# A change to a kernel

A Trainium2 kernel in raw Bass. Each change is traced through the code before it is run; then its result is given, and at the end why.

## The inputs

From the reference program:

~~~python
kernel_name = 'mk_xattn_ffn_d2_seqx_r8_957b13'
~~~

The reference program's inputs, by name, type and shape:

~~~text
x: float32 [4, 256, 256]
ctx_1024: float32 [4, 256, 128]
fside_BxSx2_0: float32 [4, 256, 2]
L0_xattn_Wq: float32 [256, 256]
L0_xattn_Wkv: float32 [128, 512]
L0_xattn_Wout: float32 [256, 256]
L0_xattn_bout: float32 [256]
L0_ffn_router_weight: float32 [16, 256]
L0_ffn_e_bias: float32 [16]
L0_ffn_w_up: float32 [16, 256, 128]
L0_ffn_w_down: float32 [16, 128, 256]
L0_ffn_shared_up: float32 [256, 512]
L0_ffn_shared_down: float32 [512, 256]
L1_xattn_Wq: float32 [256, 256]
L1_xattn_bq: float32 [256]
L1_xattn_Wk: float32 [128, 256]
L1_xattn_bk: float32 [256]
L1_xattn_Wv: float32 [128, 256]
L1_xattn_bv: float32 [256]
L1_xattn_Wkv_dca: float32 [128, 512]
L1_xattn_bkv_dca: float32 [512]
L1_xattn_qn_w: float32 [16]
L1_xattn_qn_b: float32 [16]
L1_xattn_kn_w: float32 [16]
L1_xattn_kn_b: float32 [16]
L1_xattn_kn_dca_w: float32 [16]
L1_xattn_kn_dca_b: float32 [16]
L1_xattn_Wo: float32 [256, 256]
L1_xattn_bo: float32 [256]
L1_ffn_gate_w: float32 [60, 256]
L1_ffn_shared_gate_w: float32 [1, 256]
L1_ffn_w13: float32 [60, 352, 256]
L1_ffn_w2: float32 [60, 256, 176]
L1_ffn_se_gate_up_w: float32 [1408, 256]
L1_ffn_se_down_w: float32 [256, 704]
~~~

## The kernel

This version passes the check below. Parts that the changes do not touch are left out, as marked.

~~~python
from contextlib import ExitStack
import numpy as np
import concourse.bass as bass
from concourse import mybir
from concourse.alu_op_type import AluOpType as ALU
ACT = mybir.ActivationFunctionType
F32 = mybir.dt.float32
BF16 = mybir.dt.bfloat16
U32 = mybir.dt.uint32
AX_X = mybir.AxisListType.X
P = 128
D = 256
KD = D // P
B = 4
S = 256
T = B * S
NT = T // P
QT = S // P
CD = 128
G = 8
# ... lines 21 to 24 left out
MAIN = S - DCA
# ... lines 26 to 37 left out
        self.rows = PARTS * self.hd
# ... lines 39 to 41 left out
        self.scale = scale
# ... lines 43 to 50 left out
    def __init__(self, eng, sem, base=0):
        self.eng, self.sem, self.base, self.n = eng, sem, base, 0
    def link(self, ins):
        self.n += 1
        ins.then_inc(self.sem, 1)
        self.eng.wait_ge(self.sem, self.base + self.n)
# ... lines 57 to 60 left out
    def sb(self, name, shape, dt=F32, ctx=None):
        return (ctx or self.ctx).enter_context(self.nc.sbuf_tensor(name, shape, dt))
    def sem(self, name, ctx=None):
        s = (ctx or self.ctx).enter_context(self.nc.semaphore(name))
        if ctx is not None:
            self.stage_sems.append(s)
        return s
# ... lines 68 to 81 left out
def layernorm_vector(nc, dve, chain, m, eps, root_in, root_out, xn_ready, stats_ready=False):
# ... lines 83 to 87 left out
        ins = nc.vector.bn_aggr(m.mv[:, i, :], m.bn[:, i, :])
    chain.link(ins)
    rsqrt_vector(nc, dve, chain, m.mv[:, :, 1], eps, [m.rstd[:, j, :] for j in range(4)], root_in, root_out)
    for i in range(NT):
        nc.vector.tensor_scalar(m.xn[:, i, :], m.xs[:, i, :], m.mv[:, i, 0:1], m.rstd[:, 2, i:i + 1],
                                ALU.subtract, ALU.mult).then_inc(xn_ready, 1)
# ... lines 94 to 98 left out
        ins = nc.tensor.transpose(m.ps[:, bank, c * P:(c + 1) * P], src[:, c * P:(c + 1) * P], m.ident[:])
# ... lines 100 to 102 left out
        ins = nc.scalar.activation(dst[:, c, i * P:(i + 1) * P], m.ps[:, bank, c * P:(c + 1) * P], ACT.Identity,
                                   bias=bias[:, c:c + 1])
# ... lines 105 to 108 left out
def matmul_tile(nc, out, xT, i, w, bias=None, ones=None):
    for c in range(KD):
        ins = nc.tensor.matmul(out, xT[:, c, i * P:(i + 1) * P], w[:, c, :], start=(c == 0),
                               stop=(c == KD - 1 and bias is None))
    if bias is not None:
        ins = nc.tensor.matmul(out, ones, bias, start=False, stop=True)
# ... lines 115 to 129 left out
        ins = nc.tensor.transpose(m.ps[:, SPLIT_BANKS[s % SB], j * P:(j + 1) * P],
                                  tile[:, 4 * th + j, half * P:(half + 1) * P], m.ident[:])
# ... lines 132 to 134 left out
    for part, rows in enumerate(Q_ROWS if src == "q" else K_ROWS):
# ... lines 136 to 138 left out
def prep_l0(nc, m, io, block, ctx):
    lay = L0
    def sem(n):
        return m.sem("p0_" + n, ctx)
# ... lines 143 to 157 left out
    ps = m.ps
# ... lines 159 to 161 left out
    def _(sp):
        sp.dma_start(m.xs[:], io["x"].rearrange("b (i p) d -> p (b i) d", p=P)).then_inc(ld_x, 16)
# ... lines 164 to 190 left out
    def _(pe):
# ... lines 192 to 204 left out
        for i in range(NT + 1):
# ... lines 206 to 216 left out
            if i >= 1:
# ... lines 218 to 221 left out
                matmul_tile(nc, ps[:, 4 + t % 2, 0:D], m.xT, t, wq).then_inc(q_ps, 1)
# ... lines 223 to 264 left out
    def _(act):
# ... lines 266 to 273 left out
        for i in range(NT):
# ... lines 275 to 279 left out
            transposed_copy(nc, m, i, 2 + i % 2, m.xT).then_inc(xt_ready, 1)
# ... lines 281 to 303 left out
def split_scalar(nc, act, m, splits, split_ps, part_dma, hi_ready, rest_ready, mid_ready):
    def high(s):
# ... lines 306 to 308 left out
        nc.scalar.copy(m.part[:, s % SB, 0, :], m.ps[:, SPLIT_BANKS[s % SB], :]).then_inc(hi_ready, 1)
    high(splits[0])
    for s in splits:
# ... lines 312 to 314 left out
        nc.scalar.copy(m.part[:, s % SB, 1, :], m.rest[:, s % SB, :]).then_inc(mid_ready, 1)
# ... lines 316 to 338 left out
def load_side(eng, m, lay, dst, src, loaded, u, b):
    bt, g = u // lay.groups, u % lay.groups
    GT, hd = G // lay.row_tiles, lay.hd
    for k in range(lay.row_tiles):
        row, dims = k * P // 2, (g * G + k * GT) * hd
# ... lines 344 to 353 left out
def load_ones(pool, m, io, lay, ks):
    for b in range(UNIT_BUFS[lay.name]):
        for k in range(lay.row_tiles):
            row = k * P // 2
            pool.dma_start(ks[row + lay.rows:row + lay.krows, b, :, :],
                           io[lay.name + "_ones"][:, 0:G // lay.row_tiles, :]).then_inc(m.ones_ld[lay.name], 16)
def attention(nc, m, lay, io, block, w_dram, b_dram, v_bias=None):
    U, GR, R, SH, W, hd = lay.units, lay.groups, lay.rows, lay.shifts, lay.vw, lay.hd
    cuts = ((0, S),) if SH == 1 else ((0, MAIN), (MAIN, S))
    v = m.v0 if lay is L0 else m.v1
    ps = m.ps
    CT = 4 // SH
# ... lines 366 to 372 left out
    GT = G // RT
    with ExitStack() as ctx:
        def sem(n):
            return m.sem(lay.name + "a_" + n, ctx)
# ... lines 377 to 427 left out
        def _(pool):
            nc.gpsimd.memset(zero_row, 0.0).then_inc(zero_row_set, 1)
            def normalise(c):
# ... lines 431 to 449 left out
                if SH == 2:
                    pool.wait_ge(weighted, c + 1)
                    parts = ctxv[:, c % 2, :, :, :].rearrange("p q (n s) e -> p q n s e", s=SH)
# ... lines 453 to 460 left out
        def _(pe):
            turned = [0]
            maxed = [0]
            def scores(n, k):
# ... lines 465 to 473 left out
                _, row, col = lay.place(i, k)
# ... lines 475 to 492 left out
            def shifted_scores(n):
# ... lines 494 to 499 left out
                for kt in range(QT):
                    for k in range(2):
                        _, row, col = lay.place(i, k)
# ... lines 503 to 506 left out
            def values(c):
# ... lines 508 to 510 left out
                for kt in range(QT):
                    for j in range(CT):
                        n, k = CT // 2 * c + j % (CT // 2), j // (CT // 2)
                        head = n // UP % GR * G + lay.place(n % UP, k)[0]
                        row = j * P // CT
# ... lines 516 to 540 left out
            def projected(i):
# ... lines 542 to 546 left out
                matmul_tile(nc, ps[:, out_bank(i) + 1, 0:D], m.xT, i, ow).then_inc(out_ps, 1)
# ... lines 548 to 580 left out
        def _(dve):
# ... lines 582 to 613 left out
            def added(i):
                bank = NT // 2 + 1 if i == NT - 1 else 1
                dve.wait_ge(out_ps, i + 1)
                nc.vector.tensor_tensor(m.xs[:, i, :], m.xs[:, i, :], ps[:, bank, 0:D], ALU.add).then_inc(out_used, 1)
# ... lines 618 to 640 left out
        def _(act):
# ... lines 642 to 647 left out
            def exponentials(n):
# ... lines 649 to 651 left out
                nc.scalar.activation(prob[:, n % PROBS, :, :, :].rearrange("p h k q -> p (h k q)"),
                                     ps[:, 2 + 2 * (n % 2):4 + 2 * (n % 2), :].rearrange("p b n -> p (b n)"),
                                     ACT.Exp, scale=lay.scale).then_inc(t_exp, 1)
            def copied_sums(gi):
# ... lines 656 to 658 left out
                nc.scalar.copy(sumsT[:, gi % 2, :], ps[:, 6, :]).then_inc(sums_copied, 1)
# ... lines 660 to 687 left out
HT = T // 2
GRP, GSZ = 4, 4
def route_and_experts_l0(nc, m, io):
    with ExitStack() as ctx:
        def sem(n):
            return m.sem("r0_" + n, ctx)
        def sb(n, shape, dt=F32):
            return m.sb("r0_" + n, [P] + shape, dt, ctx)
# ... lines 696 to 706 left out
        sup, sdown, ysh = sb("sup", [SH0, KD, I0]), sb("sdown", [SH0, D]), sb("ysh", [4, D])
        relu, hid = sb("relu", [2, HT]), sb("hid", [2, HT])
        up_ps, relu_done, hid_done, down_ps, y_copied, added = (sem(n) for n in (
# ... lines 710 to 726 left out
        ps = m.ps
        block = ctx.enter_context(nc.Block())
        @block.sync
        def _(sp):
# ... lines 731 to 741 left out
            sp.dma_start(m.qw[:, 0:KD, :], io["L1_xattn_Wq"].rearrange("(c p) n -> p c n", p=P)).then_inc(q_ld, 16)
            sp.dma_start(m.qw[:, KD, :], io["L1_xattn_bq"].partition_broadcast(P)).then_inc(q_ld, 16)
# ... lines 744 to 755 left out
        def _(pe):
# ... lines 757 to 766 left out
            def outputs(n):
                half, e = n // SH0, n % SH0
                pe.wait_ge(hid_done, n + 1)
                for t in range(4):
                    if half and e == 0:
                        pe.wait_ge(y_copied, t + 1)
                    ins = nc.tensor.matmul(ps[:, 2 + t, 0:D], hid[:, n % 2, t * P:(t + 1) * P], sdown[:, e, :],
                                           start=(e == 0), stop=(e == SH0 - 1))
                ins.then_inc(down_ps, 1)
# ... lines 776 to 802 left out
            def routed_outputs(n, slot, half, first):
                pe.wait_ge(e_hid_done, n + 1)
                for t in range(4):
                    if first:
                        pe.wait_ge(y_copied, NT)
# ... lines 808 to 843 left out
        def _(pool):
# ... lines 845 to 856 left out
            def add_half(half):
                for t in range(4):
                    pool.wait_ge(y_copied, 4 * half + t + 1)
                    i = 4 * half + t
                    nc.gpsimd.tensor_tensor(m.xs[:, i, :], m.xs[:, i, :], ysh[:, t, :], ALU.add).then_inc(added, 1)
            for n in range(2 * SH0):
# ... lines 863 to 865 left out
                nc.gpsimd.tensor_tensor(hid[:, n % 2, :], relu[:, n % 2, :], relu[:, n % 2, :], ALU.mult
                                        ).then_inc(hid_done, 1)
# ... lines 868 to 881 left out
        def _(act):
            layernorm_scalar(nc, act, m, root_in, root_out)
            for i in range(NT):
                act.wait_ge(xt_ps, i + 1)
                transposed_copy(nc, m, i, i % 2, m.xT).then_inc(xt_ready, 1)
# ... lines 887 to 895 left out
            def copy_half(half):
                act.wait_ge(down_ps, SH0 * (half + 1))
                for t in range(4):
                    if half:
                        act.wait_ge(added, t + 1)
                    nc.scalar.copy(ysh[:, t, :], ps[:, 2 + t, 0:D]).then_inc(y_copied, 1)
            for n in range(2 * SH0):
                act.wait_ge(up_ps, n + 1)
                if n >= 2:
                    act.wait_ge(hid_done, n - 1)
# ... lines 906 to 950 left out
        def _(dve):
# ... lines 952 to 987 left out
            v.tensor_tensor(m.comb[:, :, 0:E0], biased[:], bcast(den[:], 2, E0), ALU.mult).then_inc(comb_ready, 1)
            dve.wait_ge(comb_ready, 1)
            dve.wait_ge(added, NT)
# ... lines 991 to 1038 left out
            def body(g, first, last):
                for k in range(4):
                    n = 4 * g + k
                    for t in range(4):
                        i = 4 * (k % 2) + t
                        dve.wait_ge(e_down_ps, 16 * g + 4 * k + t + 1)
                        nc.vector.scalar_tensor_tensor(
                            m.xs[:, i, :], m.ps[:, 2 + t, 0:D], m.comb[:, i, 2 * g + k // 2:2 * g + k // 2 + 1], m.xs[:, i, :],
                            ALU.mult, ALU.add).then_inc(e_added, 1)
# ... lines 1048 to 1059 left out
        ins = matmul_tile(nc, m.ps[:, bank, i * n:(i + 1) * n], m.xT, i, w)
# ... lines 1061 to 1063 left out
        ins = nc.vector.max(top8[:, i, :], values[:, i, :])
    link(ins)
    for i in range(NT):
        ins = nc.vector.max_index(idx8[:, i, :], top8[:, i, :], values[:, i, :])
# ... lines 1068 to 1074 left out
NORM_W, NORM_B = (0, 2, 4), (1, 3, 5)
QN, KN, KDN = range(3)
HH = NT // 2 * L1.heads
# ... lines 1078 to 1085 left out
        ins = nc.tensor.transpose(m.ps[:, SPLIT1_BANKS[s], j * P:(j + 1) * P],
                                  tile[:, 4 * th + j, half * P:(half + 1) * P], m.ident[:])
    return ins
def split1_high(nc, m, s):
    for lo, hi, which in key_groups(s in K_SPLITS):
        ins = nc.scalar.activation(by_batch(m.part[:, s % SB, 0, :])[:, :, lo:hi],
                                   by_batch(m.ps[:, SPLIT1_BANKS[s], :])[:, :, lo:hi], ACT.Identity,
                                   bias=m.norm_T[:, NORM_B[which]:NORM_B[which] + 1],
                                   scale=m.norm_T[:, NORM_W[which]:NORM_W[which] + 1])
# ... lines 1095 to 1097 left out
        ins = nc.vector.scalar_tensor_tensor(by_batch(m.rest[:, s % SB, :])[:, :, lo:hi],
                                             by_batch(m.ps[:, SPLIT1_BANKS[s], :])[:, :, lo:hi],
                                             m.norm_T[:, NORM_W[which]:NORM_W[which] + 1],
                                             by_batch(m.part[:, s % SB, 0, :])[:, :, lo:hi], ALU.mult, ALU.subtract)
# ... lines 1102 to 1104 left out
        ins = nc.scalar.activation(by_batch(m.part[:, s % SB, 1, :])[:, :, lo:hi],
                                   by_batch(m.rest[:, s % SB, :])[:, :, lo:hi], ACT.Identity,
                                   bias=m.norm_T[:, NORM_B[which]:NORM_B[which] + 1])
# ... lines 1108 to 1110 left out
        ins = nc.vector.scalar_tensor_tensor(by_batch(m.part[:, s % SB, 2, :])[:, :, lo:hi],
                                             by_batch(m.rest[:, s % SB, :])[:, :, lo:hi],
                                             m.norm_T[:, NORM_B[which]:NORM_B[which] + 1],
                                             by_batch(m.part[:, s % SB, 1, :])[:, :, lo:hi], ALU.add, ALU.subtract)
# ... lines 1115 to 1131 left out
def prep_q1(nc, m, io, block, ctx):
    lay, H, hd = L1, L1.heads, L1.hd
    def sem(n):
        return m.sem("pq_" + n, ctx)
# ... lines 1136 to 1146 left out
    ps = m.ps
# ... lines 1148 to 1170 left out
    def _(pe):
        for i in range(NT + 1):
# ... lines 1173 to 1180 left out
            if i >= 1:
# ... lines 1182 to 1185 left out
                matmul_tile(nc, ps[:, 2 + t % 2, 0:D], m.xT, t, m.qw).then_inc(q_ps, 1)
# ... lines 1187 to 1189 left out
    def _(dve):
        chain = Chain(dve, step)
        link, v = chain.link, nc.vector
# ... lines 1193 to 1197 left out
        def scale_half(th):
            own = slice(th * HH, (th + 1) * HH)
            dve.wait_ge(summed, 4 * th + 4)
            link(v.tensor_scalar(hwork[:, 0, own], hvar[:, 4 * th:4 * th + 4, :].rearrange("p i h -> p (i h)"),
                                 1.0 / hd, 1e-6, ALU.mult, ALU.add))
            rsqrt_vector(nc, dve, chain, hwork[:, 0, own], None, [hwork[:, j, own] for j in range(4)],
                         hroot_in, hroot_out, th + 1)
            tiles = m.q_tm[:, 4 * th:4 * th + 4, :].rearrange("p i (h e) -> p (i h) e", h=H)
            v.tensor_tensor(tiles, tiles, bcast(hwork[:, 2, own], 2, hd), ALU.mult).then_inc(scaled, 1)
# ... lines 1207 to 1209 left out
        def biased(i):
            dve.wait_ge(q_ps, i + 1)
            v.tensor_tensor(m.q_tm[:, i, :], ps[:, 2 + i % 2, 0:D], m.qw[:, KD, :], ALU.add).then_inc(cent, 1)
# ... lines 1213 to 1240 left out
    def _(act):
# ... lines 1242 to 1247 left out
        def roots(th):
            own = slice(th * HH, (th + 1) * HH)
            act.wait_ge(hroot_in, th + 1)
            nc.scalar.activation(hwork[:, 1, own], hwork[:, 3, own], ACT.Sqrt).then_inc(hroot_out, 1)
# ... lines 1252 to 1259 left out
        def copied(i):
            act.wait_ge(xt_ps, i + 1)
            transposed_copy(nc, m, i, 4 + i % 2, m.xT).then_inc(xt_ready, 1)
# ... lines 1263 to 1275 left out
        copied(7)
        square(6)
        square(7)
        roots(1)
        high(2)
        high(3)
# ... lines 1282 to 1288 stand in the diff
BLOCKS = E1 + OVER
FURTHER = OVER // ROUND
EARLY = 12
# ... lines 1292 to 1299 stand in the diff
def ring_loads(b):
    q, counts = b // 2, 0
    for p in range(q % (RING // 2), q + 1, RING // 2):
        counts += 32 if 2 * p < E1 else 64
    return counts
def load_weights(eng, m, io, b):
    w13, w2, s = ring_slot(m, b)
    sem = m.ew_loaded[b % RING // 2]
    eng.dma_start(w13[:, s:s + 2, :, :], io["L1_w13"][b:b + 2, :, :].rearrange("a (c p) n -> p a c n", p=P)
                  ).then_inc(sem, 16)
    eng.dma_start(w2[:, s:s + 2, :, :], io["L1_w2"][b:b + 2, :, :].rearrange("a (c p) n -> p a c n", p=HC)
                  ).then_inc(sem, 16)
def load_further(sp, m, io, b):
    for a in (b, b + 1):
        w13, w2, s = ring_slot(m, a)
        o = a - E1
        e = sp.value_load(m.over[0:1, 1 + o:2 + o], min_val=0, max_val=E1 - 1)
        for w, dram, pp in ((w13, "L1_w13", P), (w2, "L1_w2", HC)):
            sp.dma_start(w[:, s, :, :], io[dram][bass.ds(e, 1), :, :].rearrange("a (c p) n -> p (a c) n", p=pp)
                         ).then_inc(m.ew_loaded[b % RING // 2], 16)
def further_blocks(nc, link, m, cmp, over_f, incl):
    v, iota, half = nc.vector, m.iota, OVER // 2
    for a in range(2):
        own = slice(a * half, (a + 1) * half)
        link(v.tensor_tensor(cmp, bcast(incl[:], 1, half), bcast(iota[:, own], 2, E1), ALU.is_le))
# ... lines 1325 to 1329 left out
def fetch_rows(nc, m, b):
    nc.gpsimd.indirect_dma_start(m.xg[:, b % XBUF, :], None, m.x_rows, bass.IndirectOffsetOnAxis(m.row[:, b:b + 1], 0)
                                 ).then_inc(m.x_loaded[b % XBUF], 16)
def route_shared_l1(nc, m, io):
    with ExitStack() as ctx:
        def sem(n):
            return m.sem("r1_" + n, ctx)
        def sb(n, shape, dt=F32, parts=P):
            return m.sb("r1_" + n, [parts] + shape, dt, ctx)
        NC = E1 + 1
        gw, iota = sb("gw", [KD, NC]), m.iota
# ... lines 1341 to 1343 left out
        hot = sb("hot", [TOP1, NT, E1])
        mask_bf = sb("mask_bf", [NT, E1], BF16)
        upper, upper_bf, ones_bf = sb("upper", [P]), sb("upper_bf", [P], BF16), sb("ones_bf", [P], BF16)
        count, marks, extra, incl = sb("count", [E1]), sb("marks", [NT]), sb("extra", [E1]), sb("incl", [E1])
        shift, picked = sb("shift", [E1]), sb("picked", [TOP1, NT])
        slot_of = logit[:, :, 0:E1]
        ones_e = sb("ones_e", [E1])
        dest, turn, blk, low, value = (sb(n, [TOP1, NT]) for n in ("dest", "turn", "blk", "low", "value"))
# ... lines 1352 to 1372 stand in the diff
        def _(sp):
            sp.dma_start(gw[:], io["L1_gates_T"].rearrange("(c p) n -> p c n", p=P)).then_inc(ld, 16)
            sp.dma_start(m.iota[:], io["iota"].partition_broadcast(P)).then_inc(ld, 16)
# ... lines 1376 to 1386 stand in the diff
            for j in range(TOP1):
                sp.dma_start(m.x_rows[j * T:(j + 1) * T, :].rearrange("(i p) d -> p i d", p=P), m.xn[:]
                             ).then_inc(m.x_sent, 16)
            for q in range(PAIRS, RING // 2):
# ... lines 1391 to 1423 stand in the diff
                    for j in range(i + 1):
                        nc.tensor.matmul(ps[:, 7, i * E1:(i + 1) * E1], (upper_bf if j == i else ones_bf)[:],
                                         mask_bf[:, j, :], start=(j == 0), stop=(j == i))
                for j in range(NT):
                    ins = nc.tensor.matmul(ps[:, 6, 0:E1], ones_bf[:], mask_bf[:, j, :],
                                           start=(j == 0), stop=(j == NT - 1))
                ins.then_inc(rank_ps, 1)
            def table(i):
                pe.wait_ge(blk_ready, i + 1)
                for j in range(TOP1):
                    ins = nc.tensor.matmul(ps[:, 6, 0:2 * BLOCKS], at_low[:, i % 2, j, :], at_blk[:, i % 2, j, :],
                                           start=(i == 0 and j == 0), stop=(i == NT - 1 and j == TOP1 - 1))
                ins.then_inc(table_ps, 1)
# ... lines 1437 to 1440 left out
                transpose_tile(nc, m, 4 + i % 2, m.xn[:, i, :]).then_inc(xt_ps, 1)
            pe.wait_ge(xt_ready, NT)
            pe.wait_ge(ld, 80)
            for i in range(NT):
                ins = matmul_tile(nc, ps[:, 6, i * NC:(i + 1) * NC], m.xT, i, gw)
# ... lines 1446 to 1479 stand in the diff
                transposed_copy(nc, m, i, 4 + i % 2, m.xT).then_inc(xt_ready, 1)
            act.wait_ge(logit_ready, 1)
            nc.scalar.activation(m.gate[:], logit[:, :, E1], ACT.Sigmoid).then_inc(gate_ready, 1)
            act.wait_ge(exp_in, 1)
# ... lines 1484 to 1525 stand in the diff
            link, v = chain.link, nc.vector
            layernorm_vector(nc, dve, chain, m, 1e-5, root_in, root_out, xn_ready, True)
# ... lines 1528 to 1533 stand in the diff
            v.tensor_copy(logit[:].rearrange("p i e -> p (i e)"), ps[:, 6, 0:NT * NC]).then_inc(logit_ready, 1)
            dve.wait_ge(logit_ready, 1)
            lg = logit[:, :, 0:E1]
            link(v.tensor_reduce(top[:], lg, AX_X, ALU.max))
            v.tensor_tensor(hot[:, 0, :, :], lg, bcast(top[:], 2, E1), ALU.subtract).then_inc(exp_in, 1)
# ... lines 1539 to 1541 left out
            link(v.tensor_tensor(prob[:], hot[:, 1, :, :], bcast(top[:], 2, E1), ALU.mult))
            top_indices(nc, link, prob, topw, idx8, idxf)
            for j in range(TOP1):
# ... lines 1545 to 1555 left out
            link(v.tensor_tensor_scan(incl[:], ones_e[:], extra[:], 0.0, ALU.mult, ALU.add))
            link(v.tensor_tensor(count[:], incl[:], extra[:], ALU.subtract))
            link(v.tensor_tensor(extra[:], count[:], iota[:, 0:E1], ALU.subtract))
            link(v.tensor_scalar(shift[:], extra[:], float(E1 - 1), float(P), ALU.add, ALU.mult))
            rank = ps[:, 7, 0:NT * E1].rearrange("p (i e) -> p i e", i=NT)
            link(v.tensor_scalar(prob[:], rank, float(P), None, ALU.is_ge))
            link(v.tensor_tensor(slot_of, prob[:], bcast(shift[:], 1, NT), ALU.mult))
            link(v.tensor_tensor(prob[:], slot_of, rank, ALU.add))
            link(v.scalar_tensor_tensor(slot_of, bcast(iota[:, 0:E1], 1, NT), float(P), prob[:], ALU.mult, ALU.add))
            link(v.tensor_tensor(hot[:], hot[:], bcast(slot_of, 1, TOP1), ALU.mult))
            link(v.tensor_reduce(picked[:], hot[:], AX_X, ALU.add))
            link(v.tensor_scalar(value[:], picked[:], 1.0 / P, float(0.5 / P - 0.5), ALU.mult, ALU.add))
# ... lines 1568 to 1570 left out
            v.scalar_tensor_tensor(low[:], blk[:], float(-P), picked[:], ALU.mult, ALU.add).then_inc(slot_ready, 1)
            dve.wait_ge(slot_ready, 1)
            for i in range(NT):
                if i >= 2:
                    dve.wait_ge(table_ps, i - 1)
                v.tensor_tensor(at_low[:, i % 2, :, :], bcast(iota[:], 1, TOP1), bcast(low[:, :, i], 2, P), ALU.is_equal)
                for j in range(TOP1):
                    for a, val in enumerate((value[:, j, i:i + 1], topw[:, i, j:j + 1])):
                        ins = v.tensor_scalar(at_blk[:, i % 2, j, a * BLOCKS:(a + 1) * BLOCKS], iota[:, 0:BLOCKS],
# ... lines 1580 to 1587 stand in the diff
    with ExitStack() as ctx:
        def sem(n):
            return m.sem("f2_" + n, ctx)
        xg, x_loaded = m.xg, m.x_loaded
        xgT = m.sb("f2_xgT", [P, 4, D], ctx=ctx)
        act_g = m.sb("f2_act_g", [P, 2, I1], ctx=ctx)
        hid = m.sb("f2_hid", [P, 2, I1], ctx=ctx)
        hidT = m.sb("f2_hidT", [HC, 2, 2 * P], ctx=ctx)
        yb = m.sb("f2_yb", [P, YBUF, D], ctx=ctx)
        y_sent = [sem(f"y_sent{j}") for j in range(YBUF)]
        xt_ps, xt_done, gu_ps, silu_done, hid_done, ht_ps, ht_done, y_ps, y_done = (sem(n) for n in (
            "xt_ps", "xt_done", "gu_ps", "silu_done", "hid_done", "ht_ps", "ht_done", "y_ps", "y_done"))
        block = ctx.enter_context(nc.Block())
        ps = m.ps
        def all_rounds(eng, run, settled=lambda last: None):
# ... lines 1603 to 1613 left out
        def _(sp):
            def loads(first, last):
                for b in range(max(first, RING), last, 2):
                    sp.wait_ge(y_ps, b - RING + 2)
# ... lines 1618 to 1623 left out
        def _(pool):
            def fetch(b):
                if b >= XBUF:
                    pool.wait_ge(xt_ps, b - XBUF + 1)
                fetch_rows(nc, m, b)
            def send(b):
                pool.wait_ge(y_done, b + 1)
                nc.gpsimd.indirect_dma_start(m.y_rows, bass.IndirectOffsetOnAxis(m.row[:, b:b + 1], 0),
                                             yb[:, b % YBUF, :], None).then_inc(y_sent[b % YBUF], 16)
            def run(first, last):
                for b in range(first, last):
                    if b + FETCH < BLOCKS:
                        fetch(b + FETCH)
                    send(b)
            def settled(last):
                for b in range(last, min(last + FETCH, BLOCKS)):
                    pool.wait_ge(x_loaded[b % XBUF], 16 * (b // XBUF + 1))
                for b in range(last - YBUF, last):
# ... lines 1642 to 1644 left out
        def _(pe):
            def turn_x(b):
# ... lines 1647 to 1649 left out
                for c in range(KD):
                    ins = nc.tensor.transpose(ps[:, 6 + b % 2, c * P:(c + 1) * P], xg[:, b % XBUF, c * P:(c + 1) * P],
                                              m.ident[:])
                ins.then_inc(xt_ps, 1)
            def gate_up(b):
                w13, _, s = ring_slot(m, b)
                if b % 2 == 0:
                    pe.wait_ge(m.ew_loaded[b % RING // 2], ring_loads(b))
                pe.wait_ge(xt_done, b + 1)
                if b >= 2:
                    pe.wait_ge(hid_done, b - 1)
                for c in range(KD):
                    ins = nc.tensor.matmul(ps[:, b % 2, 0:2 * I1], xgT[:, b % 4, c * P:(c + 1) * P], w13[:, s, c, :],
                                           start=(c == 0), stop=(c == KD - 1))
                ins.then_inc(gu_ps, 1)
            def turn_hid(b):
                pe.wait_ge(hid_done, b + 1)
                if b >= 2:
                    pe.wait_ge(ht_done, b - 1)
                for c in range(2):
                    ins = nc.tensor.transpose(ps[0:HC, 2 + b % 2, c * P:(c + 1) * P],
                                              hid[:, b % 2, c * HC:(c + 1) * HC], m.ident[:])
                ins.then_inc(ht_ps, 1)
            def outputs(b):
                _, w2, s = ring_slot(m, b)
                pe.wait_ge(ht_done, b + 1)
                if b >= 2:
                    pe.wait_ge(y_done, b - 1)
                for c in range(2):
                    ins = nc.tensor.matmul(ps[:, 4 + b % 2, 0:D], hidT[:, b % 2, c * P:(c + 1) * P], w2[:, s, c, :],
                                           start=(c == 0), stop=(c == 1))
                ins.then_inc(y_ps, 1)
# ... lines 1682 to 1698 left out
        def _(act):
            def copy_x(b):
                act.wait_ge(xt_ps, b + 1)
                if b >= 4:
                    act.wait_ge(gu_ps, b - 3)
                nc.scalar.copy(xgT[:, b % 4, :], ps[:, 6 + b % 2, 0:D]).then_inc(xt_done, 1)
            def silu(b):
                act.wait_ge(gu_ps, b + 1)
                if b >= 2:
                    act.wait_ge(hid_done, b - 1)
                nc.scalar.activation(act_g[:, b % 2, :], ps[:, b % 2, 0:I1], ACT.Silu).then_inc(silu_done, 1)
            def run(first, last):
# ... lines 1711 to 1715 left out
                for b in range(first, last):
                    act.wait_ge(ht_ps, b + 1)
                    if b >= 2:
                        act.wait_ge(y_ps, b - 1)
                    nc.scalar.copy(hidT[:, b % 2, :], ps[0:HC, 2 + b % 2, 0:2 * P]).then_inc(ht_done, 1)
# ... lines 1721 to 1726 left out
        def _(dve):
            def multiply(b):
                dve.wait_ge(silu_done, b + 1)
                if b >= 2:
                    dve.wait_ge(ht_ps, b - 1)
                nc.vector.tensor_tensor(hid[:, b % 2, :], act_g[:, b % 2, :], ps[:, b % 2, I1:2 * I1], ALU.mult
                                        ).then_inc(hid_done, 1)
            m.clear_sems(dve)
            def run(first, last):
                multiply(first)
                multiply(first + 1)
                for b in range(first, last):
                    if b + 2 < last:
                        multiply(b + 2)
                    dve.wait_ge(y_ps, b + 1)
                    if b >= YBUF:
                        dve.wait_ge(y_sent[b % YBUF], 16 * (b // YBUF))
                    nc.vector.tensor_scalar(yb[:, b % YBUF, :], ps[:, 4 + b % 2, 0:D], m.row_w[:, b:b + 1], None,
                                            ALU.mult).then_inc(y_done, 1)
            all_rounds(dve, run)
def combine_and_store(nc, m, out):
    with ExitStack() as ctx:
        def sem(n):
            return m.sem("cs_" + n, ctx)
# ... lines 1751 to 1757 left out
        def _(sp):
            for i in range(NT):
                sp.dma_start(yt[:, i, :, :], tiles[i]).then_inc(fetched[i], 16)
            for i in range(NT):
                sp.wait_ge(total, i + 1)
                sp.dma_start(out_tiles[i], m.xs[:, i, :]).then_inc(m.stored, 16)
# ... lines 1764 to 1770 left out
        def _(dve):
            link = Chain(dve, step).link
            for i in range(NT):
# ... lines 1774 to 1777 left out
                nc.vector.tensor_tensor(m.xs[:, i, :], m.xs[:, i, :], yt[:, i, 2, :], ALU.add).then_inc(total, 1)
def build(nc, io, out):
    with ExitStack() as ctx:
        m = Mem(nc, ctx)
        m.xs = m.sb("xs", [P, NT, D])
        m.xn = m.sb("xn", [P, NT, D])
        m.xT = m.sb("xT", [P, KD, T])
# ... lines 1785 to 1787 left out
        m.ident = m.sb("ident", [P, P])
# ... lines 1789 to 1791 left out
        m.gate = m.sb("gate", [P, NT])
        m.ew13 = m.sb("ew13", [P, EARLY, KD, 2 * I1])
        m.ew2 = m.sb("ew2", [HC, EARLY, 2, D])
        m.ew_loaded = [m.sem(f"ew_loaded{j}") for j in range(RING // 2)]
        m.x_sent, m.stored = m.sem("x_sent"), m.sem("stored")
# ... lines 1797 to 1799 left out
        m.row, m.row_w = m.sb("row", [P, BLOCKS], U32), m.sb("row_w", [P, BLOCKS])
        m.over = m.sb("over", [1, 1 + OVER], U32)
        m.x_rows = nc.dram_tensor("x_rows", [ROWS + BLOCKS, D], F32, kind="Internal").ap()
        m.y_rows = nc.dram_tensor("y_rows", [ROWS + BLOCKS, D], F32, kind="Internal").ap()
        m.ps = ctx.enter_context(nc.psum_tensor("ps", [P, 8, 512], F32))
        m.stacks = {lay.name: {n: nc.dram_tensor(f"{lay.name}_{n}_stacks", [D, PARTS, T], BF16, kind="Internal").ap()
                               for n in ("q", "k")} for lay in (L0, L1)}
        with ExitStack() as scope:
            m.ctxT = m.sb("ctxT_sb", [CD, T], ctx=scope)
# ... lines 1809 to 1814 left out
            m.norm_T, m.vb_T = m.sb("norm_T", [P, 6], ctx=scope), m.sb("vb_T", [P, KD], ctx=scope)
# ... lines 1816 to 1822 left out
            with ExitStack() as early:
                m.qw = m.sb("qw", [P, KD + 1, D], ctx=early)
                with ExitStack() as layer:
                    m.f0_up = m.sb("f0_up", [P, 2, KD, I0], ctx=layer)
# ... lines 1827 to 1836 left out
        with ExitStack() as scope:
            m.ew13b = m.sb("ew13b", [P, RING - EARLY, KD, 2 * I1], ctx=scope)
            m.ew2b = m.sb("ew2b", [HC, RING - EARLY, 2, D], ctx=scope)
            m.iota = m.sb("iota", [P, P], ctx=scope)
            m.xg = m.sb("xg", [P, XBUF, D], ctx=scope)
# ... lines 1842 to 1846 left out
def host_layout(inputs):
    io = {n: np.ascontiguousarray(a) for n, a in inputs.items()}
    io["ctxT"] = np.ascontiguousarray(np.asarray(io.pop("ctx_1024")).reshape(T, CD).T)
    io["ident"] = np.eye(P, dtype=np.float32)
    io["ones_row"] = np.ones((1, P), np.float32)
    io["l0_ones"] = np.ones((2, G, S), np.float32)
    keys = np.arange(S) < MAIN
    io["l1_ones"] = np.broadcast_to(np.stack([keys, keys, ~keys, ~keys])[:, None, :], (4, G, S)).astype(np.float32)
    io["pmask"] = np.ascontiguousarray(np.stack([keys, ~keys]).astype(np.float32).reshape(2, QT, P).transpose(2, 1, 0))
    io["iota"] = np.arange(P, dtype=np.float32)
    io["later"] = np.tril(np.ones((GRP, GRP), np.float32), -1)
    io["L0_router_T"] = np.ascontiguousarray(io["L0_ffn_router_weight"].T)
    up, down = io.pop("L0_ffn_shared_up"), io.pop("L0_ffn_shared_down")
    io["L0_up"] = np.concatenate([io.pop("L0_ffn_w_up"), up.reshape(D, SH0, I0).transpose(1, 0, 2)])
    io["L0_down"] = np.concatenate([io.pop("L0_ffn_w_down"), down.reshape(SH0, I0, D)])
    wmain = np.concatenate([io.pop("L1_xattn_Wk"), io.pop("L1_xattn_Wv")], axis=1)
    bmain = np.concatenate([io.pop("L1_xattn_bk"), io.pop("L1_xattn_bv")])[None]
    io["L1_wmain"], io["L1_bmain"] = (
        np.ascontiguousarray(a.reshape(-1, L1.heads, 2, L1.hd).transpose(0, 2, 1, 3).reshape(-1, 2 * D))
        for a in (wmain, bmain))
    norm = [io.pop("L1_xattn_" + n + "_" + a) for n in ("qn", "kn", "kn_dca") for a in ("w", "b")]
    io["L1_norm_T"] = np.ascontiguousarray(np.stack([np.tile(a, P // L1.hd) for a in norm], axis=1))
    io["L1_vb_T"] = np.ascontiguousarray(np.stack([io["L1_bmain"][0, D:], io["L1_xattn_bkv_dca"][D:]]
# ... lines 1870 to 1878 stand in the diff
    io["dest"] = np.ascontiguousarray(dest.transpose(2, 0, 1))
    io["empty"] = np.arange(ROWS, ROWS + BLOCKS, dtype=np.float32)
    io["upper"] = np.triu(np.ones((P, P), np.float32), 1)
    return io
def kernel(**inputs):
    import concourse.bacc as bacc
# ... lines 1885 to 1887 left out
    io = {n: nc.dram_tensor("in_" + n, a.shape, mybir.dt.from_np(a.dtype), kind="ExternalInput").ap()
          for n, a in arrays.items()}
# ... lines 1890 to 1893 left out
~~~

## The check

Each version is built for the chip and then run in the instruction-level simulator with its race detector on. The run must end, and the outputs must be finite and agree with the reference within bounds. A version can fail by a data race, a semaphore race, a deadlock, NaN or inf, wrong values, a read of memory that it has not written, or a refusal by the build. The simulator fills memory that was never written with NaN and refuses most reads of bytes that still belong to an earlier tile.

## Change 1, to the kernel above

~~~diff
--- before.py
+++ after.py
@@ -1282,7 +1282,9 @@
         mid(2)
         mid(3)
 E1, I1, TOP1 = 60, 176, 4
-SH1 = 704 // I1
+I1S = 704
+CH = -(-I1S // P)
+LAST = I1S - (CH - 1) * P
 HC = I1 // 2
 ROUND = 12
 OVER = -(-(T * TOP1 // P) // ROUND) * ROUND
@@ -1292,8 +1294,12 @@
 RING = 24
 PAIRS = EARLY // 2
 ROWS = TOP1 * T
-MASK_STEP, TABLE_STEP = 7, 15
+HALVES, TILES = 2, NT // 2
+UNITS = HALVES * CH
+MASK_UNIT, TABLE_UNIT = 0, 3
+HBUF, YSH = 3, 3
 XBUF, YBUF, FETCH = 11, 4, 8
+FETCH_UNIT, FETCH_AT = UNITS - 3, (0, 2, 5, FETCH)
 def ring_slot(m, b):
     s = b % RING
     return (m.ew13, m.ew2, s) if s < EARLY else (m.ew13b, m.ew2b, s - EARLY)
@@ -1352,21 +1358,22 @@
         at_low, at_blk = sb("at_low", [2, TOP1, P]), sb("at_blk", [2, TOP1, 2 * BLOCKS])
         many = at_blk[:, 0, :, :].rearrange("p j n -> p (j n)")[:, 0:E1 * (NT - 1)].rearrange("p (e n) -> p e n", e=E1)
         over_cmp = at_blk[:].rearrange("p a j n -> p (a j n)")[:, 0:OVER // 2 * E1].rearrange("p (o e) -> p o e", e=E1)
-        row_f, empty = sb("row_f", [BLOCKS]), sb("empty", [BLOCKS])
+        row_f, empty = at_low[:, 0, 0, 0:BLOCKS], sb("empty", [BLOCKS])
         over_f = sb("over_f", [1 + OVER])
-        act_g, lin, hid, hidT = sb("act_g", [2, I1]), sb("lin", [2, I1]), sb("hid", [2, I1]), sb("hidT", [2, 2 * P], parts=HC)
-        ysh = sb("ysh", [2, D])
+        hid, lin = sb("hid", [HBUF, TILES * P]), sb("lin", [2, TILES * P])
+        zeros_bf = sb("zeros_bf", [2 * D], BF16, parts=1)
+        ysh = m.xg[:, FETCH:FETCH + YSH, :]
         zero_row = ysh[0:BLOCKS, 0, :]
         ld, step, root_in, root_out, xn_ready, xt_ps, xt_ready, logit_ps, logit_ready, exp_in, exp_out = (
             sem(n) for n in ("ld", "step", "root_in", "root_out", "xn_ready", "xt_ps", "xt_ready", "logit_ps",
                              "logit_ready", "exp_in", "exp_out"))
         mask_ready, rank_ps, gate_ready, slot_ready, blk_ready, table_ps, row_ready = (sem(n) for n in (
             "mask_ready", "rank_ps", "gate_ready", "slot_ready", "blk_ready", "table_ps", "row_ready"))
-        gu_ps, silu_done, hid_done, ht_ps, ht_done, y_ps, y_copied, added, zero_set, zero_sent = (sem(n) for n in (
-            "gu_ps", "silu_done", "hid_done", "ht_ps", "ht_done", "y_ps", "y_copied", "added", "zero_set", "zero_sent"))
-        sw_loaded = [sem(f"sw_loaded{e}") for e in range(SH1)]
-        sw13, sw2 = sb("sw13", [SH1, KD, 2 * I1]), sb("sw2", [SH1, 2, D], parts=HC)
-        STEPS = SH1 * NT
+        gu_ps, silu_done, hid_done, y_ps, y_copied, added, zero_set, zero_sent = (sem(n) for n in (
+            "gu_ps", "silu_done", "hid_done", "y_ps", "y_copied", "added", "zero_set", "zero_sent"))
+        sw_loaded = [sem(f"sw_loaded{c}") for c in range(CH)]
+        sw2_loaded = sem("sw2_loaded")
+        sw13, sw2 = sb("sw13", [KD, 2 * I1S]), sb("sw2", [CH, D])
         ps = m.ps
         block = ctx.enter_context(nc.Block())
         @block.sync
@@ -1376,11 +1383,15 @@
             sp.dma_start(upper[:], io["upper"]).then_inc(ld, 16)
             sp.dma_start(dest[:], io["dest"]).then_inc(ld, 16)
             sp.dma_start(empty[:], io["empty"].partition_broadcast(P)).then_inc(ld, 16)
-            for e in range(SH1):
-                sp.dma_start(sw13[:, e, :, :], io["L1_shared_w13"][e].rearrange("(c p) n -> p c n", p=P)
-                             ).then_inc(sw_loaded[e], 16)
-                sp.dma_start(sw2[:, e, :, :], io["L1_shared_w2"][e].rearrange("(c p) n -> p c n", p=HC)
-                             ).then_inc(sw_loaded[e], 16)
+            for c in range(CH):
+                own = slice(2 * c * P, min(2 * (c + 1) * P, 2 * I1S))
+                sp.dma_start(sw13[:, :, own], io["L1_shared_w13"].rearrange("(k p) n -> p k n", p=P)[:, :, own]
+                             ).then_inc(sw_loaded[c], 16)
+                if c == 1:
+                    sp.dma_start(sw2[:, 0:CH - 1, :], io["L1_shared_w2"][0:(CH - 1) * P, :].rearrange(
+                        "(c p) n -> p c n", p=P)).then_inc(sw2_loaded, 16)
+                    sp.dma_start(sw2[0:LAST, CH - 1, :], io["L1_shared_w2"][(CH - 1) * P:I1S, :]
+                                 ).then_inc(sw2_loaded, 16)
             sp.wait_ge(zero_set, 1)
             sp.dma_start(m.x_rows[ROWS:ROWS + BLOCKS, :], zero_row).then_inc(zero_sent, 16)
             sp.wait_ge(xn_ready, NT)
@@ -1391,33 +1402,33 @@
                 load_weights(sp, m, io, 2 * q)
         @block.tensor
         def _(pe):
-            def gate_up(k):
-                i, e = k // SH1, k % SH1
-                if i == 0:
-                    pe.wait_ge(sw_loaded[e], 32)
-                if k >= 2:
-                    pe.wait_ge(silu_done, k - 1)
-                for c in range(KD):
-                    ins = nc.tensor.matmul(ps[:, k % 2, 0:2 * I1], m.xT[:, c, i * P:(i + 1) * P], sw13[:, e, c, :],
-                                           start=(c == 0), stop=(c == KD - 1))
+            def gate_up(q):
+                h, c = q // CH, q % CH
+                if h == 0:
+                    pe.wait_ge(sw_loaded[c], 16)
+                if q >= 2:
+                    pe.wait_ge(silu_done, q - 1)
+                for a in range(2 if c < CH - 1 else 1):
+                    own = slice((2 * c + a) * P, (2 * c + a + 1) * P)
+                    for k in range(KD):
+                        ins = nc.tensor.matmul(ps[:, 2 * (q % 2) + a, :], sw13[:, k, own],
+                                               m.xT[:, k, h * TILES * P:(h + 1) * TILES * P],
+                                               start=(k == 0), stop=(k == KD - 1))
                 ins.then_inc(gu_ps, 1)
-            def turn_hid(k):
-                pe.wait_ge(hid_done, k + 1)
-                if k >= 2:
-                    pe.wait_ge(ht_done, k - 1)
-                for c in range(2):
-                    ins = nc.tensor.transpose(ps[0:HC, 2 + k % 2, c * P:(c + 1) * P],
-                                              hid[:, k % 2, c * HC:(c + 1) * HC], m.ident[:])
-                ins.then_inc(ht_ps, 1)
-            def outputs(k):
-                i, e = k // SH1, k % SH1
-                pe.wait_ge(ht_done, k + 1)
-                if e == 0 and i >= 2:
-                    pe.wait_ge(y_copied, i - 1)
-                for c in range(2):
-                    ins = nc.tensor.matmul(ps[:, 4 + i % 2, 0:D], hidT[:, k % 2, c * P:(c + 1) * P], sw2[:, e, c, :],
-                                           start=(e == 0 and c == 0), stop=(e == SH1 - 1 and c == 1))
-                ins.then_inc(y_ps, 1)
+            def outputs(q):
+                h, c = q // CH, q % CH
+                rows = P if c < CH - 1 else LAST
+                pe.wait_ge(hid_done, q + 1)
+                if q == 0:
+                    pe.wait_ge(sw2_loaded, 32)
+                for t in range(TILES):
+                    if c == 0 and h > 0:
+                        pe.wait_ge(y_copied, (h - 1) * TILES + t // 2 * 2 + 2)
+                    if c == 0 and t % 2 == 0:
+                        nc.tensor.matmul(ps[:, 4 + t // 2, :], zeros_bf[:, 0:P], zeros_bf[:], start=True, stop=False)
+                    nc.tensor.matmul(ps[:, 4 + t // 2, (t % 2) * D:(t % 2 + 1) * D],
+                                     hid[0:rows, q % HBUF, t * P:(t + 1) * P], sw2[0:rows, c, :],
+                                     start=False, stop=(c == CH - 1 and t % 2 == 1)).then_inc(y_ps, 1)
             def ranks():
                 pe.wait_ge(mask_ready, 1)
                 for i in range(NT):
@@ -1446,34 +1457,37 @@
             ins.then_inc(logit_ps, 1)
             gate_up(0)
             gate_up(1)
-            turn_hid(0)
-            for k in range(STEPS):
-                if k + 2 < STEPS:
-                    gate_up(k + 2)
-                if k + 1 < STEPS:
-                    turn_hid(k + 1)
-                outputs(k)
-                if k == MASK_STEP:
+            for q in range(UNITS):
+                if q + 2 < UNITS:
+                    gate_up(q + 2)
+                if TABLE_UNIT < q <= TABLE_UNIT + NT // 2:
+                    table(2 * (q - TABLE_UNIT) - 1)
+                outputs(q)
+                if q == MASK_UNIT:
                     ranks()
-                if TABLE_STEP <= k < TABLE_STEP + NT:
-                    table(k - TABLE_STEP)
+                if TABLE_UNIT <= q < TABLE_UNIT + NT // 2:
+                    table(2 * (q - TABLE_UNIT))
         @block.scalar
         def _(act):
-            def silu(k):
-                act.wait_ge(gu_ps, k + 1)
-                if k >= 2:
-                    act.wait_ge(hid_done, k - 1)
-                nc.scalar.activation(act_g[:, k % 2, :], ps[:, k % 2, 0:I1], ACT.Silu)
-                nc.scalar.copy(lin[:, k % 2, :], ps[:, k % 2, I1:2 * I1]).then_inc(silu_done, 1)
+            def silu(q):
+                b, last = 2 * (q % 2), q % CH == CH - 1
+                rows, up = (slice(0, LAST), ps[LAST:2 * LAST, b, :]) if last else (slice(0, P), ps[:, b + 1, :])
+                act.wait_ge(gu_ps, q + 1)
+                if q >= 2:
+                    act.wait_ge(hid_done, q - 1)
+                if q >= HBUF:
+                    act.wait_ge(y_ps, TILES * (q - HBUF + 1))
+                nc.scalar.activation(hid[rows, q % HBUF, :], ps[rows, b, :], ACT.Silu)
+                nc.scalar.copy(lin[rows, q % 2, :], up).then_inc(silu_done, 1)
             def shared_tile(i):
-                act.wait_ge(y_ps, SH1 * (i + 1))
+                act.wait_ge(y_ps, TILES * (CH * (i // TILES + 1) - 1) + i % TILES // 2 * 2 + 2)
                 if i == 0:
                     act.wait_ge(gate_ready, 1)
                     act.wait_ge(zero_sent, 16)
-                if i >= 2:
-                    act.wait_ge(added, i - 1)
-                nc.scalar.activation(ysh[:, i % 2, :], ps[:, 4 + i % 2, 0:D], ACT.Identity, scale=m.gate[:, i:i + 1]
-                                     ).then_inc(y_copied, 1)
+                if i >= YSH:
+                    act.wait_ge(added, i - YSH + 1)
+                nc.scalar.activation(ysh[:, i % YSH, :], ps[:, 4 + i % TILES // 2, i % 2 * D:(i % 2 + 1) * D], ACT.Identity,
+                                     scale=m.gate[:, i:i + 1]).then_inc(y_copied, 1)
             layernorm_scalar(nc, act, m, root_in, root_out)
             for i in range(NT):
                 act.wait_ge(xt_ps, i + 1)
@@ -1484,42 +1498,37 @@
             nc.scalar.activation(hot[:, 1, :, :], hot[:, 0, :, :], ACT.Exp).then_inc(exp_out, 1)
             silu(0)
             silu(1)
-            for k in range(STEPS):
-                act.wait_ge(ht_ps, k + 1)
-                if k >= 2:
-                    act.wait_ge(y_ps, k - 1)
-                nc.scalar.copy(hidT[:, k % 2, :], ps[0:HC, 2 + k % 2, 0:2 * P]).then_inc(ht_done, 1)
-                if k + 2 < STEPS:
-                    silu(k + 2)
-                if k % SH1 == 0 and k >= SH1:
-                    shared_tile(k // SH1 - 1)
-            shared_tile(NT - 1)
+            for q in range(2, UNITS):
+                silu(q)
+                if q % CH == 1:
+                    for t in range(TILES):
+                        shared_tile((q // CH - 1) * TILES + t)
+            for t in range(TILES):
+                shared_tile(NT - TILES + t)
         @block.gpsimd
         def _(pool):
-            def multiply(k):
-                pool.wait_ge(silu_done, k + 1)
-                if k >= 2:
-                    pool.wait_ge(ht_ps, k - 1)
-                nc.gpsimd.tensor_tensor(hid[:, k % 2, :], act_g[:, k % 2, :], lin[:, k % 2, :], ALU.mult
+            def multiply(q):
+                rows = slice(0, P if q % CH < CH - 1 else LAST)
+                pool.wait_ge(silu_done, q + 1)
+                nc.gpsimd.tensor_tensor(hid[rows, q % HBUF, :], hid[rows, q % HBUF, :], lin[rows, q % 2, :], ALU.mult
                                         ).then_inc(hid_done, 1)
             def add_tile(i):
                 pool.wait_ge(y_copied, i + 1)
-                nc.gpsimd.tensor_tensor(m.xs[:, i, :], m.xs[:, i, :], ysh[:, i % 2, :], ALU.add).then_inc(added, 1)
+                nc.gpsimd.tensor_tensor(m.xs[:, i, :], m.xs[:, i, :], ysh[:, i % YSH, :], ALU.add).then_inc(added, 1)
             nc.gpsimd.memset(zero_row, 0.0).then_inc(zero_set, 1)
-            multiply(0)
-            multiply(1)
-            for k in range(STEPS):
-                if k + 2 < STEPS:
-                    multiply(k + 2)
-                if k % SH1 == 2 and k >= SH1:
-                    add_tile(k // SH1 - 1)
-                if STEPS - FETCH <= k + 2 < STEPS:
-                    b = k + 2 - STEPS + FETCH
-                    if b == 0:
-                        pool.wait_ge(row_ready, 1)
-                        pool.wait_ge(m.x_sent, 16 * TOP1)
-                    fetch_rows(nc, m, b)
-            add_tile(NT - 1)
+            for q in range(UNITS):
+                multiply(q)
+                if q % CH == 2 and q > CH:
+                    for t in range(TILES):
+                        add_tile((q // CH - 1) * TILES + t)
+                if q == FETCH_UNIT:
+                    pool.wait_ge(row_ready, 1)
+                    pool.wait_ge(m.x_sent, 16 * TOP1)
+                if q >= FETCH_UNIT:
+                    for b in range(FETCH_AT[q - FETCH_UNIT], FETCH_AT[q - FETCH_UNIT + 1]):
+                        fetch_rows(nc, m, b)
+            for t in range(TILES):
+                add_tile(NT - TILES + t)
         @block.vector
         def _(dve):
             chain = Chain(dve, step)
@@ -1528,6 +1537,7 @@
             dve.wait_ge(ld, 80)
             v.tensor_copy(upper_bf[:], upper[:])
             v.memset(ones_bf[:], 1.0)
+            v.memset(zeros_bf[:], 0.0)
             v.memset(ones_e[:], 1.0)
             v.tensor_scalar(marks[:], iota[:, 1:1 + NT], float(P), None, ALU.mult)
             dve.wait_ge(logit_ps, 1)
@@ -1580,8 +1590,8 @@
                                               blk[:, j, i:i + 1], val, ALU.is_equal, ALU.mult)
                 ins.then_inc(blk_ready, 1)
             dve.wait_ge(table_ps, NT)
-            link(v.tensor_tensor(row_f[:], ps[:, 6, 0:BLOCKS], empty[:], ALU.add))
-            v.tensor_copy(m.row[:], row_f[:]).then_inc(row_ready, 1)
+            link(v.tensor_tensor(row_f, ps[:, 6, 0:BLOCKS], empty[:], ALU.add))
+            v.tensor_copy(m.row[:], row_f).then_inc(row_ready, 1)
             v.tensor_copy(m.row_w[:], ps[:, 6, BLOCKS:2 * BLOCKS])
             further_blocks(nc, link, m, over_cmp, over_f, incl)
 def routed_l1(nc, m, io):
@@ -1870,9 +1880,9 @@
                                                   ).reshape(2, KD, P).transpose(2, 0, 1))
     io["L1_gates_T"] = np.concatenate([io.pop("L1_ffn_gate_w"), io.pop("L1_ffn_shared_gate_w")]).T.copy()
     gate_up, down = io.pop("L1_ffn_se_gate_up_w"), io.pop("L1_ffn_se_down_w")
-    w13 = gate_up.reshape(2, SH1, I1, D).transpose(1, 0, 2, 3).reshape(SH1, 2 * I1, D)
-    io["L1_shared_w13"] = w13.transpose(0, 2, 1).copy()
-    io["L1_shared_w2"] = down.T.reshape(SH1, I1, D).copy()
+    cuts = [slice(a * I1S + c * P, a * I1S + min((c + 1) * P, I1S)) for c in range(CH) for a in range(2)]
+    io["L1_shared_w13"] = np.concatenate([gate_up[own] for own in cuts]).T.copy()
+    io["L1_shared_w2"] = down.T.copy()
     io["L1_w13"] = io.pop("L1_ffn_w13").transpose(0, 2, 1).copy()
     io["L1_w2"] = io.pop("L1_ffn_w2").transpose(0, 2, 1).copy()
     dest = np.arange(ROWS, dtype=np.float32).reshape(TOP1, NT, P) - ROWS
~~~

### Trace

1. Hunks in order.
 - Constants: I1S=704, CH=6, LAST=704-640=64, TILES=4, UNITS=12, HBUF=YSH=3, MASK_UNIT=0, TABLE_UNIT=3, FETCH_UNIT=9, FETCH_AT=(0,2,5,8).
 - Buffers: `row_f` aliases `at_low`; `ysh` and `zero_row` alias `m.xg` slots 8 to 10; `hid`, `lin`, `zeros_bf`, `sw13`, `sw2` get new shapes; `ht_ps` and `ht_done` go; `sw2_loaded` comes.
 - sp: the shared weights load in column chunks.
 - PE: `gate_up` uses banks 0 to 3, `outputs` uses banks 4 and 5, and tables are placed anew.
 - act: `silu(q)`, `shared_tile(i)` and their loop.
 - pool: `multiply(q)`, `add_tile(i)`, the fetches and their loop.
 - dve: a `zeros_bf` memset and the `row_f` spelling.
 - host: new `L1_shared_w13` and `L1_shared_w2` layouts.

2. Space. Per partition, old: sw13 11264 + sw2 8192 + three of 1408 (act_g, lin, hid) + hidT 2048 + ysh 2048 + row_f 384 = 28160 bytes. New: sw13 2*1408*4=11264, sw2 6144, hid 6144, lin 4096, zeros_bf 1024, in all 28672. Growth is 512 bytes. The total of the other tensors cannot be formed here, so the sum stops.

3. Weight layout. `cuts` gives, for c=0, gate rows 0:128 then up rows 704:832; for c=5, gate 640:704 then up 1344:1408. Columns per chunk are 256, and 128 for c=5 at 1280:1408. The sp slice for c=5 is `slice(1280, min(1536, 1408))`, which agrees. In `gate_up`, c=5 has a=0 only, with own=1280:1408, so partitions 0:64 hold gate and 64:128 hold up. `silu` reads `ps[LAST:2*LAST, b, :]`, partitions 64 to 127, and writes `lin[0:64]`. Both start on a quadrant, and the operands of `multiply` then both start at partition 0. `sw2[0:64, 5, :]` receives rows 640:704. The indices fit.

4. Operands. The gate matmul writes 512 fp32 columns, one whole bank, which the Trainium skill's PSUM page allows. lhsT is [128,128] and rhs is `m.xT[:, k, h*512:(h+1)*512]`. GpSimd's compute here touches only `hid`, `lin`, `ysh` and `xs`, all SBUF, so the ban on PSUM holds.

5. Does a later tile's start flag wipe its neighbour in bank 4? A `zeros_bf` matmul with `start=True` covers all 512 columns at c==0, t even, and every real matmul has `start=False`. All bits are set after the zero write, so the real ones add. Per the PSUM page that is the sound form for two column groups in one bank.

6. Who writes `zeros_bf` before PE reads it? The memset is on dve ahead of the `logit_ready` copy. Act waits for `logit_ready` and `exp_in` before `silu(0)`, `multiply(0)` follows, and PE waits `hid_done` 1. The chain is complete.

7. Banks 4 and 5 against act. `shared_tile(0)` waits y_ps 4*5+2=22, which is outputs(5) through t=1; tile 2 waits 24; tile 4 waits 46; tile 7 waits 48. In outputs(6), t=0 waits y_copied 2 and t=2 waits y_copied 4. Readers and writers of each bank are separated.

8. Tables. At q=3 table(0) runs; q=4: table(1), outputs, table(2); q=5: 3 and 4; q=6: 5 and 6; q=7: 7 only. All eight run in order. `row_f` is written after `table_ps` 8, when every read of `at_low` slot 0 is over.

9. `ysh` in `m.xg`: the fetches here cover b=0 to 7, slots 0 to 7, while `ysh` uses 8 to 10. The zero row in slot 8 is released by `act.wait_ge(zero_sent, 16)` in tile 0. No overlap is seen.

10. `hid` slot reuse: silu(3) rewrites slot 0 after y_ps 4*(3-3+1)=4, so outputs(0) is done. `lin` slot 0 at silu(2) waits hid_done 1, so multiply(0) is done. Gate banks: gate_up(2) waits silu_done 1. These close.

11. Can the `ysh` ring of three drain? Act's loop from q=2: `silu(q)`, then at `q % CH == 1` it runs shared tiles. The first such q is 7:
 - silu(7) needs gu_ps 8 (issued in PE's trip 5), hid_done 6 and y_ps 20; all arrive, and silu_done reaches 8.
 - shared_tile(0), (1), (2) need y_ps 22, 22, 24, plus gate and zero_sent. They raise y_copied to 3.
 - shared_tile(3): `if i >= YSH: act.wait_ge(added, i - YSH + 1)`, so it waits for added 1.
 - silu(8) is issued only after that tile, in trip q=8.

12. Who raises `added` to 1? Only `add_tile(0)`. In pool's loop, `multiply(q)` comes first, then `if q % CH == 2 and q > CH`. q=2 fails `q > CH`, and the first trip to qualify is q=8. So before `add_tile(0)` the pool must pass `multiply(8)`, whose line is `pool.wait_ge(silu_done, q + 1)`, that is 9.

13. Is there another source for silu_done 9? Each `silu` raises it once, and silu(0) to silu(7) give 8. The ninth is silu(8), which stands behind shared_tile(3) in act's queue. So act waits for added 1, pool waits for silu_done 9, and each needs the other. The sequencer wait sits in program order on each engine, so nothing can pass it.

14. Can PE break it? In trip 7, gate_up(9) waits silu_done 8, which holds. outputs(6) at t=0 and t=1 needs y_copied 2, but t=2 needs y_copied 4, and only 3 tiles were copied. PE in fact stops there in trip 6, a third party to the stall. No timing avoids it, since every count is fixed.

15. The remainder: pool's fetches at q=9 to 11 need row_ready, which needs table(7) in PE's trip 7, never reached. Tiles 4 to 7 at the end would interleave well, because pool has no multiply left there. The fault lies only with tiles 0 to 3.

16. Weighing: layout, banks and zero seeding hold up. The cycle shared_tile(3) → add_tile(0) → multiply(8) → silu(8) → shared_tile(3) is met on every schedule. Nothing earlier found would end the run first. The forecast is a deadlock.

Verdict before the run: it deadlocks (chance of passing: 2 in 100).

### Result

The version deadlocked.

~~~text
DeadlockException: Deadlock detected!
simulate(): machine quiescent with 60 timeline(s) still parked — deadlock:
  core 0 I-6949: parked on SemWait { wait: SyncWait { sync_type: semaphore, id: 226, ant_name: Some("r1_y_copied"), wait_mode: sem_ge_imm, wait_value: Some(4), wait_reg: None }, receive_overhead_ns: 29 }
  core 0 I-7070: parked on SemWait { wait: SyncWait { sync_type: semaphore, id: 225, ant_name: Some("r1_added"), wait_mode: sem_ge_imm, wait_value: Some(1), wait_reg: None }, receive_overhead_ns: 8 }
[cut]
~~~

## Trying a fix

Steps 11 to 13 found it: I-7070, parked on `r1_added` for 1, is `shared_tile(3)`; I-6949, on `r1_y_copied` for 4, is `outputs(6)` at t=2, as step 14 has it. The rest is cut. `add_tile(0)` must precede `multiply(8)`; trip 7 supplies this and keeps the three-slot ring.

~~~diff
--- before.py
+++ after.py
@@ -1519,5 +1519,5 @@
             for q in range(UNITS):
                 multiply(q)
-                if q % CH == 2 and q > CH:
+                if q % CH == 1 and q > CH:
                     for t in range(TILES):
                         add_tile((q // CH - 1) * TILES + t)
~~~

In trip 7 the pool needs only silu_done 8, raised before `shared_tile(0)`, so `add_tile(0)` can raise `added` for tile 3. PE then gets y_copied 4, and silu(8) and multiply(8) follow. Tile 3 needs y_ps 24, from outputs(5), which needs hid_done 6, so no new cycle forms. Counts and space are unchanged. The remaining risk is a fault the deadlock hid, such as the accumulation groups of banks 4 and 5 or a race in later code. Chance of passing: 85 in 100.

The patched version passed the check.

The run confirms that trip 7 breaks the cycle; nothing was run on a chip. The patch cures the fault. "`add_tile(0)` must precede `multiply(8)`" is too strong: moving act's tiles behind `silu(8)`, with its test at `q % CH == 2 and q > CH`, would also break the cycle. "needs only silu_done 8" holds for `multiply(7)`; the four adds also wait for y_copied. The patch gives up issuing `multiply(8)` ahead of those adds.

## Why change 1 failed

The deciding rule comes from the code: each engine passes its waits in program order and the counts are fixed. Before the change, act issued one shared tile per group of four steps, and `shared_tile(i)` waited for `added` i-1. The pool reached that add in step 4i-2, behind `multiply(4*i)`, whose `silu(4*i)` act had issued six steps ahead of `shared_tile(i)`. A chip would be harmed too, since the cycle is in the semaphore program; the Trainium skill's page on debugging hangs names an unsatisfiable set of waits as a cause.

The trace in hindsight. Steps 11 to 13 decided it. One slip stands in step 14: "In trip 7, gate_up(9) waits silu_done 8, which holds". Trip 7 is never reached, because `outputs(6)` in trip 6 stops at t=2, as the same step then says; the last gate product issued is gate_up(8). The patched version's pass settles the doubts of steps 3 to 10 for the simulator only: weight layout, zero seeding, table placement and the `m.xg` alias. Step 2 could not form the space total from the printed lines.

To carry over. When a change issues a batch of tiles through a ring with fewer slots than the batch, check that the consumer frees each slot the batch must reuse without passing a wait whose increment stands, directly or through another engine, behind that batch in the producer's own queue.
